# Expert stage: merging of dispatched rows moved one group ahead on the Vector engine, with scatter row ids split into a four-deep staging ring and a two-deep scatter buffer

A Trainium2 kernel in raw Bass, reviewed for correctness before it was run.

## The reference

~~~python
import numpy as np
import jax
import jax.numpy as jnp
def _softmax(x, axis=-1):
    return jax.nn.softmax(x, axis=axis)
def _gelu(x):
    return jax.nn.gelu(x, approximate=True)
def _silu(x):
    return jax.nn.silu(x)
def _sigmoid(x):
    return jax.nn.sigmoid(x)
def _layernorm(x, axis=-1, eps=1e-05):
    m = jnp.mean(x, axis=axis, keepdims=True)
    v = jnp.var(x, axis=axis, keepdims=True)
    return (x - m) / jnp.sqrt(v + eps)
def _scatter_add(tgt, idx, src, axis=0):
    return tgt.at[idx].add(src)
def _segment_sum(src, seg, n):
    return jax.ops.segment_sum(src, seg, n)
kernel_name = 'mk_adaln_d1_jaxref_r8_ac5a52'
def setup_inputs(seed: int=0):
    np.random.seed(seed)
    _w = jnp.asarray
    def _L0_attn_setup():
        import jax, jax.numpy as jnp
        import numpy as np
        import math
        DIM = 128
        H = 16
        D = 64
        M = 64
        B = 1
        N = 256
        def _orf_omega(key):
            blocks = []
            n_blocks = (M + D - 1) // D
            for i in range(n_blocks):
                G = jax.random.normal(jax.random.fold_in(key, i), (D, D), dtype=jnp.float32)
                Q, _ = jnp.linalg.qr(G)
                blocks.append(Q.T)
            return jnp.concatenate(blocks, axis=0)[:M]
        def _phi(x, omega):
            proj = jnp.einsum('bhnd,md->bhnm', x, omega)
            norm = 0.5 * jnp.sum(x * x, axis=-1, keepdims=True)
            return jnp.exp(proj - norm) / math.sqrt(M)
        def _heads(t):
            b, n, _ = t.shape
            return t.reshape(b, n, H, D).transpose(0, 2, 1, 3)
        key = jax.random.key(seed)
        ks = jax.random.split(key, 7)
        inner = H * D
        x = jax.random.normal(ks[0], (B, N, DIM), dtype=jnp.float32)
        omega = _orf_omega(ks[1])
        wq = jax.random.normal(ks[2], (inner, DIM), dtype=jnp.float32) * 0.02
        wk = jax.random.normal(ks[3], (inner, DIM), dtype=jnp.float32) * 0.02
        wv = jax.random.normal(ks[4], (inner, DIM), dtype=jnp.float32) * 0.02
        wo = jax.random.normal(ks[5], (DIM, inner), dtype=jnp.float32) * 0.02
        bo = jnp.zeros((DIM,), dtype=jnp.float32)
        return {'x': x, 'omega': omega, 'wq': wq, 'wk': wk, 'wv': wv, 'wo': wo, 'bo': bo}
    _L0_attn_in = _L0_attn_setup()
    def _L0_ffn_setup():
        import math
        import jax, jax.numpy as jnp
        import numpy as np
        K = 2
        CAP_FACTOR = 1.0
        EPS = 1e-09
        key = jax.random.key(seed)
        ks = jax.random.split(key, 6)
        B, S, D, H, E = (4, 256, 128, 512, 8)
        x = jax.random.normal(ks[0], (B, S, D), jnp.float32)
        wg = jax.random.normal(ks[1], (D, E), jnp.float32) * 0.02
        w1 = jax.random.normal(ks[2], (E, D, H), jnp.float32) * 0.02
        b1 = jnp.zeros((E, H), jnp.float32)
        w2 = jax.random.normal(ks[3], (E, H, D), jnp.float32) * 0.02
        b2 = jnp.zeros((E, D), jnp.float32)
        return {'x': x, 'wg': wg, 'w1': w1, 'b1': b1, 'w2': w2, 'b2': b2}
    _L0_ffn_in = _L0_ffn_setup()
    _L0_c = _w((lambda *s: np.random.randn(*s).astype(np.float32) * 0.05)(4, 128))
    _L0_wmod = _w((lambda *s: np.random.randn(*s).astype(np.float32) * 0.05)(128, 6 * 128) * 128 ** (-0.5))
    _d = {'L0_attn_x': _L0_attn_in['x'], 'L0_attn_omega': _L0_attn_in['omega'], 'L0_attn_wq': _L0_attn_in['wq'], 'L0_attn_wk': _L0_attn_in['wk'], 'L0_attn_wv': _L0_attn_in['wv'], 'L0_attn_wo': _L0_attn_in['wo'], 'L0_attn_bo': _L0_attn_in['bo'], 'L0_ffn_wg': _L0_ffn_in['wg'], 'L0_ffn_w1': _L0_ffn_in['w1'], 'L0_ffn_b1': _L0_ffn_in['b1'], 'L0_ffn_w2': _L0_ffn_in['w2'], 'L0_ffn_b2': _L0_ffn_in['b2'], 'L0_c': _L0_c, 'L0_wmod': _L0_wmod}
    _x0 = _d['L0_attn_x']
    _d['L0_attn_x'] = jax.random.normal(jax.random.fold_in(jax.random.key(seed), 1), (4, 1024, 128), dtype=_x0.dtype)
    del _x0
    return _d
def reference(L0_attn_x, L0_attn_omega, L0_attn_wq, L0_attn_wk, L0_attn_wv, L0_attn_wo, L0_attn_bo, L0_ffn_wg, L0_ffn_w1, L0_ffn_b1, L0_ffn_w2, L0_ffn_b2, L0_c, L0_wmod):
    def _L0_attn_ref(x, omega, wq, wk, wv, wo, bo):
        import jax, jax.numpy as jnp
        import numpy as np
        import math
        DIM = 128
        H = 16
        D = 64
        M = 64
        B = 1
        N = 256
        def _orf_omega(key):
            blocks = []
            n_blocks = (M + D - 1) // D
            for i in range(n_blocks):
                G = jax.random.normal(jax.random.fold_in(key, i), (D, D), dtype=jnp.float32)
                Q, _ = jnp.linalg.qr(G)
                blocks.append(Q.T)
            return jnp.concatenate(blocks, axis=0)[:M]
        def _phi(x, omega):
            proj = jnp.einsum('bhnd,md->bhnm', x, omega)
            norm = 0.5 * jnp.sum(x * x, axis=-1, keepdims=True)
            return jnp.exp(proj - norm) / math.sqrt(M)
        def _heads(t):
            b, n, _ = t.shape
            return t.reshape(b, n, H, D).transpose(0, 2, 1, 3)
        b, n, _ = x.shape
        q = _heads(x @ wq.T)
        k = _heads(x @ wk.T)
        v = _heads(x @ wv.T)
        phi_q = _phi(q, omega)
        phi_k = _phi(k, omega)
        kv = jnp.einsum('bhnm,bhnd->bhnmd', phi_k, v)
        kv_cumsum = jnp.cumsum(kv, axis=2)
        k_cumsum = jnp.cumsum(phi_k, axis=2)
        out = jnp.einsum('bhnm,bhnmd->bhnd', phi_q, kv_cumsum)
        z = 1.0 / (jnp.einsum('bhnm,bhnm->bhn', phi_q, k_cumsum) + 1e-06)
        out = out * z[..., None]
        out = out.transpose(0, 2, 1, 3).reshape(b, n, H * D)
        return out @ wo.T + bo
    def _L0_ffn_ref(x, wg, w1, b1, w2, b2):
        import math
        import jax, jax.numpy as jnp
        import numpy as np
        K = 2
        CAP_FACTOR = 1.0
        EPS = 1e-09
        B, S, D = x.shape
        E = wg.shape[1]
        xt = x.reshape(-1, D)
        N = xt.shape[0]
        cap = int(math.ceil(CAP_FACTOR * K * N / E))
        logits = xt.astype(jnp.float32) @ wg.astype(jnp.float32)
        scores = jax.nn.softmax(logits, axis=-1)
        gvals, gidx = jax.lax.top_k(scores, K)
        gvals = gvals / jnp.clip(gvals.sum(-1, keepdims=True), EPS)
        offset = jnp.zeros((E,), jnp.int32)
        pos_l, keep_l = ([], [])
        for kk in range(K):
            m = jax.nn.one_hot(gidx[:, kk], E, dtype=jnp.int32)
            loc = jnp.cumsum(m, axis=0) - 1 + offset[None, :]
            offset = offset + m.sum(axis=0)
            pos = jnp.take_along_axis(loc, gidx[:, kk:kk + 1], axis=1)[:, 0]
            keep = pos < cap
            pos_l.append(jnp.where(keep, pos, 0))
            keep_l.append(keep)
        pos = jnp.stack(pos_l, axis=1)
        keep = jnp.stack(keep_l, axis=1)
        gvals = gvals * keep
        e_flat = gidx.reshape(-1)
        p_flat = pos.reshape(-1)
        kmask = keep.reshape(-1).astype(x.dtype)
        x_rep = jnp.repeat(xt, K, axis=0)
        disp = jnp.zeros((E, cap, D), x.dtype).at[e_flat, p_flat].add(x_rep * kmask[:, None])
        h = jax.nn.gelu(jnp.einsum('ecd,edh->ech', disp, w1) + b1[:, None, :], approximate=False)
        y = jnp.einsum('ech,ehd->ecd', h, w2) + b2[:, None, :]
        yk = y[e_flat, p_flat]
        w = gvals.reshape(-1).astype(x.dtype)
        out = (yk * w[:, None]).reshape(N, K, D).sum(axis=1)
        return out.reshape(B, S, D)
    x = L0_attn_x
    mod = (_silu(L0_c) @ L0_wmod).reshape(L0_c.shape[0], 6, 1, -1)
    sa, ca, ga, sb, cb, gb = (mod[:, 0], mod[:, 1], mod[:, 2], mod[:, 3], mod[:, 4], mod[:, 5])
    ga = (2 * (ga >= 0) - 1) * jnp.maximum(jnp.abs(ga), 0.25)
    gb = (2 * (gb >= 0) - 1) * jnp.maximum(jnp.abs(gb), 0.25)
    h = _layernorm(x, axis=-1) * (1 + ca) + sa
    x = x + ga * _L0_attn_ref(h, L0_attn_omega, L0_attn_wq, L0_attn_wk, L0_attn_wv, L0_attn_wo, L0_attn_bo)
    h = _layernorm(x, axis=-1) * (1 + cb) + sb
    x = x + gb * _L0_ffn_ref(h, L0_ffn_wg, L0_ffn_w1, L0_ffn_b1, L0_ffn_w2, L0_ffn_b2)
    return x
_drawn_inputs = setup_inputs
def setup_inputs(seed=0):
    import zlib
    import numpy as np
    out = dict(_drawn_inputs(seed))
    spreads = {'L0_attn_bo': (0.0, 0.32), 'L0_ffn_b1': (0.0, 0.8), 'L0_ffn_b2': (0.0, 0.465)}
    factors = {'L0_attn_omega': 8.0,
     'L0_attn_wq': 8.0,
     'L0_attn_wk': 8.0,
     'L0_attn_wv': 8.0,
     'L0_attn_wo': 8.0,
     'L0_ffn_wg': 3.209,
     'L0_ffn_w1': 6.043,
     'L0_ffn_w2': 5.489}
    for name, (base, spread) in spreads.items():
        noise = np.random.default_rng([zlib.crc32(name.encode()), seed]).standard_normal(out[name].shape)
        drawn = base * np.exp(spread * noise) if base else spread * noise
        out[name] = jnp.asarray(drawn.astype(out[name].dtype))
    for name, factor in factors.items():
        out[name] = (out[name] * factor).astype(out[name].dtype)
    return out
~~~

## The kernel before

This version passed the check below.

Parts that the change does not touch are left out, as marked.

~~~python
from contextlib import ExitStack
import concourse.bass as bass
from concourse import mybir
F32 = mybir.dt.float32
F32R = mybir.dt.float32r
BF16 = mybir.dt.bfloat16
I32 = mybir.dt.int32
U32 = mybir.dt.uint32
ALU = mybir.AluOpType
ACT = mybir.ActivationFunctionType
AX = mybir.AxisListType.X
P = 128
def build(nc, x, omega, wq, wk, wv, wo, bo, wg, w1, b1, w2, b2, cond, wmod, out):
    B, S, D = x.shape
    M, DH = omega.shape
    HD = wq.shape[0]
    H = HD // DH
    NP = H // 2
    E, _, HID = w1.shape
    KH = HID // P
    N = B * S
    NCH = N // P
    CPB = S // P
    SHIFT = CPB.bit_length() - 1
    CAP = (2 * N + E - 1) // E
    NSL = E * CAP // P
    TPE = CAP // P
    GS = 4
    NG = NSL // GS
    RW = D + 3
    BLANK = 8
    VW = DH + 1
    PW = 2 * VW
    SKIP = 200000
    FEATURE_SCALE = float(M) ** -0.5
    assert D == P and DH == 64 and M == 64 and E == 8 and CAP % (GS * P) == 0 and HD == 1024
    dispatched = nc.dram_tensor("dispatched", [2 * E * CAP, RW], F32, kind="Internal").ap()
    y_rows = nc.dram_tensor("y_rows", [2 * N, D], F32, kind="Internal").ap()
    with ExitStack() as ctx:
        def sb(name, shape, dt=F32):
            return ctx.enter_context(nc.sbuf_tensor(name, shape, dt))
        sems = {}
        def sem(name):
            if name not in sems:
                sems[name] = ctx.enter_context(nc.semaphore(name))
            return sems[name]
        def times(count, most=None):
            if not isinstance(count, int):
                return count
            return max(count, 0) if most is None else min(max(count, 0), most)
# ... lines 51 to 58 left out
        causal = sb("causal", [P, 4, P])
        keep = sb("keep", [P, NCH], U32)
        sa_col = sb("sa_col", [P, B + 1])
        ca_col = sb("ca_col", [P, B + 1])
# ... lines 63 to 83 left out
        psum = [ctx.enter_context(nc.psum_tensor(f"bank{i}", [P, 512], F32)) for i in range(8)]
# ... lines 85 to 103 left out
        def first_moments(dve, n):
            dve.wait_ge(sem("xn_ready"), n)
            moments(dve, "ln1", x_sb[:, bass.ds(n * D, D)], st1, mv1, var1, n + 1)
        def first_norm(dve, n, par):
            dve.wait_ge(sem("hT_in"), times(n - 1))
            dve.wait_ge(sem("ln1_rstd"), n + 1)
            dve.tensor_scalar(xn[par][:], x_sb[:, bass.ds(n * D, D)], mv1[:, 0:1], rs1[:, 0:1],
                              ALU.subtract, ALU.mult).then_inc(sem("xn_ready"), 1)
        def setup():
            with ExitStack() as tmp:
                def tsb(name, shape, dt=F32):
                    return tmp.enter_context(nc.sbuf_tensor(name, shape, dt))
# ... lines 116 to 126 left out
                with nc.Block() as block:
                    @block.sync
                    def _(sp):
# ... lines 130 to 148 left out
                        for i in range(2 * N // (P * BLANK)):
                            sp.dma_start(y_rows[i * P * BLANK:(i + 1) * P * BLANK, :].rearrange("(p r) d -> p (r d)", p=P),
                                         blank[0][:].rearrange("p r d -> p (r d)")[:, 0:BLANK * D]).then_inc(sem("y_zeroed"), 16)
                    @block.scalar
# ... lines 153 to 164 left out
                    def _(pool):
# ... lines 166 to 175 left out
                        pool.wait_ge(sem("p_chain"), 5)
                        nc.gpsimd.memset(blank[1][:, :, D:D + 1], float(SKIP)).then_inc(sem("blank_ready"), 1)
                        nc.gpsimd.tensor_copy(tri[:], causal[:, 0, :]).then_inc(sem("tables"), 1)
                        nc.gpsimd.memset(ones[:], 1.0).then_inc(sem("tables"), 1)
# ... lines 180 to 289 left out
        WEIGHTS = [(k, half) for k in ("q", "pq", "k", "v", "pk") for half in range(2)]
        setup()
        def attention():
            with ExitStack() as tmp:
                def tsb(name, shape, dt=F32):
                    return tmp.enter_context(nc.sbuf_tensor(name, shape, dt))
# ... lines 296 to 326 left out
                pair = tsb("pair", [P, 2])
                best = tsb("best", [P, E], U32)
                best_f = tsb("best_f", [P, 2])
                hot = tsb("hot", [P, 2 * E], BF16)
                place = tsb("place", [P, 2 * E])
                over = tsb("over", [P, 2 * E])
                slot_f = tsb("slot_f", [P, 2])
                slot = [tsb(f"slot{i}", [P, 2], I32) for i in range(2)]
                TURNS = {0: ["q0", "k0", "pq0", "pk0", "v0"], 1: ["q1", "k1", "pq1", "pk1", "v1"],
                         2: ["tk0", "tk1", "a0", "a2"], 3: ["tq0", "tq1", "a1", "a3"],
                         4: ["attT0", "o0", "o2"], 5: ["attT1", "o1", "o3"],
                         6: ["kv0", "kv1", "kv2"], 7: ["h2T", "lg", "rank", "wo", "hT"]}
                BANK = {k: b for b, ks in TURNS.items() for k in ks}
                BEFORE = {k: ks[i - 1] for ks in TURNS.values() for i, k in enumerate(ks)}
# ... lines 341 to 348 left out
                def live(c, ahead=0):
                    return not isinstance(c, int) or 0 <= c + ahead < NCH
                with nc.Block() as block:
                    @block.tensor
                    def _(pe):
                        def project(kind, c, par):
                            if kind[:-1] == "q":
                                pe.wait_ge(sem(f"v{kind[-1]}_out"), times(c + 1))
                            else:
                                pe.wait_ge(sem(BEFORE[kind] + "_out"), c + 2)
                            o = psum[BANK[kind]][:]
                            w, half = kind[:-1], int(kind[-1])
                            cols = slice(half * 512, (half + 1) * 512)
                            pe.matmul(o, h_hi[par][:], wT_hi[w][:, cols], start=True, stop=False)
                            pe.matmul(o, h_hi[par][:], wT_lo[w][:, cols], start=False, stop=False)
                            pe.matmul(o, h_lo[par][:], wT_hi[w][:, cols], start=False, stop=True).then_inc(sem(kind + "_in"), 1)
                        def features_T(kind, c, par):
                            k, half = kind[1], int(kind[2])
                            if half:
                                pe.wait_ge(sem(f"t{k}0_out"), c + 1)
# ... lines 369 to 387 left out
                        def attend(g, c, par):
# ... lines 389 to 391 left out
                            else:
                                pe.wait_ge(sem(f"o{g - 2}_out"), c + 1)
                            pe.wait_ge(sem("state_kept" if par == 0 else "kv2_out"), times(c + 1 - par))
                            for z in range(2):
                                pe.wait_ge(sem(f"a{g // 2 * 2 + z}_out"), c + 1)
# ... lines 397 to 423 left out
                        def step(c, par):
# ... lines 425 to 430 left out
                            if last:
                                pe.wait_ge(sem("hT_out"), times(c + 2, NCH))
                                pe.wait_ge(sem("h2_ready"), c - 1)
                                pe.transpose(psum[7][:, 0:P], h2_cur[par][:, 0:D], ident[:]).then_inc(sem("h2T_in"), 1)
# ... lines 435 to 462 left out
                            if tail:
                                if last:
                                    pe.wait_ge(sem("rank_out"), c - 1)
                                else:
                                    pe.wait_ge(sem("hT_out"), times(c + 2, NCH))
                                pe.wait_ge(sem("attT0_out"), c)
                                pe.wait_ge(sem("attT1_out"), c)
# ... lines 470 to 486 left out
                            if live(c, 2):
                                if tail:
                                    pe.wait_ge(sem("wo_out"), c)
                                else:
                                    pe.wait_ge(sem("hT_out"), times(c + 2))
                                pe.wait_ge(sem("xn_ready"), c + 3)
                                pe.transpose(psum[7][:, 0:P], xn[par][:], ident[:]).then_inc(sem("hT_in"), 1)
# ... lines 494 to 500 left out
                    def _(act):
                        def step(c, par):
# ... lines 503 to 515 left out
                            def exps(k):
                                act.wait_ge(sem(f"p{k}0_out"), c + 2)
                                act.wait_ge(sem(f"p{k}1_out"), c + 2)
                                act.wait_ge(sem("tq1_in" if k == "q" else "kv2_in"), times(c))
                                act.activation(phi[k][nxt][:], expo[k][:], ACT.Exp).then_inc(sem(f"phi_{k}_ready"), 1)
                            last = live(c, -2)
# ... lines 522 to 543 left out
                            if front:
                                exps("q")
                                exps("k")
                                for half in range(2):
                                    act.wait_ge(sem(f"v{half}_in"), c + 2)
                                    act.wait_ge(sem("kv2_in"), times(c))
                                    act.copy(v_sb[nxt][:, half * 8:half * 8 + 8, 0:DH],
                                             psum[half][:].rearrange("p (h d) -> p h d", d=DH)).then_inc(sem(f"v{half}_out"), 1)
                            if live(c, 2):
# ... lines 553 to 555 left out
                                apart(act)
                                act.activation(h_full[:], psum[7][:, 0:P], ACT.Identity, bias=sa_col[:, bass.ds(b, 1)],
                                               scale=ca_col[:, bass.ds(b, 1)])
                                act.wait_ge(sem("v1_in"), times(c + 1))
                                apart(act)
                                act.activation(h_hi[par][:], psum[7][:, 0:P], ACT.Identity, bias=sa_col[:, bass.ds(b, 1)],
                                               scale=ca_col[:, bass.ds(b, 1)]).then_inc(sem("hT_out"), 1)
                        on_steps(act, step)
                    @block.vector
                    def _(dve):
                        def step(c, par):
# ... lines 567 to 609 left out
                            def choose():
                                n = c - 1
                                dve.wait_ge(sem(f"sent{par}"), times(32 * ((c - 2) >> 1)))
                                dve.wait_ge(sem("lg_out"), n)
                                apart(dve)
# ... lines 615 to 646 left out
                            def find_slots():
# ... lines 648 to 651 left out
                                dve.wait_ge(sem("slot_step"), 5 * n - 3)
                                dve.scalar_tensor_tensor(out=place[:], in0=over[:], scalar=float(SKIP), in1=place[:],
                                                         op0=ALU.mult, op1=ALU.add).then_inc(sem("slot_step"), 1)
                                dve.wait_ge(sem("slot_step"), 5 * n - 2)
# ... lines 656 to 660 left out
                            if back and par == 0:
                                dve.wait_ge(sem("kv2_out"), c)
                                st = state[par][:].bitcast(U32)
                                dve.tensor_scalar(st, st, keep[:, bass.ds(c, 1)], None, ALU.bitwise_and)\
                                   .then_inc(sem("state_kept"), 2)
                            if isinstance(c, int) and c == 0:
                                dve.wait_ge(sem("later_loads"), 16 * 6)
                            if front:
# ... lines 669 to 688 left out
                            if tail:
                                dve.wait_ge(sem("x2_ready"), times(c - 1))
                                dve.wait_ge(sem("wo_in"), c)
                                dve.tensor_tensor(upd[0][:], psum[7][:, 0:D], bo_b[:], ALU.add).then_inc(sem("wo_out"), 1)
# ... lines 693 to 715 left out
                    def _(pool):
# ... lines 717 to 723 left out
                                pool.tensor_tensor(mag[:], g, sgn[:], ALU.mult).then_inc(sem("gate_step"), 1)
                                pool.wait_ge(sem("gate_step"), 5 * m + 3)
                                pool.tensor_scalar(mag[:], mag[:], 0.25, None, ALU.max).then_inc(sem("gate_step"), 1)
                                pool.wait_ge(sem("gate_step"), 5 * m + 4)
                                pool.tensor_tensor(g, sgn[:], mag[:], ALU.mult).then_inc(sem("gate_step"), 1)
                                pool.wait_ge(sem("gate_step"), 5 * m + 5)
                        def step(c, par):
                            nxt = 1 - par
                            if live(c, -2):
                                pool.wait_ge(sem("slot_ready"), c - 1)
                                apart(pool)
                                for k in range(2):
                                    pool.indirect_dma_start(
                                        out=dispatched[:, :], in_=h2_cur[par][:], in_offset=None,
                                        out_offset=bass.IndirectOffsetOnAxis(ap=slot[par][:, k:k + 1].bitcast(U32), axis=0),
                                        bounds_check=2 * E * CAP - 1, oob_is_err=False).then_inc(sem(f"sent{par}"), 16)
                            if live(c, 3):
                                rstd(pool, "ln1", var1, rs1, c + 4)
                            if live(c, -1):
                                n = c - 1
                                b = n >> SHIFT
                                xs = x_sb[:, bass.ds(n * D, D)]
                                pool.wait_ge(sem("wo_out"), c)
                                apart(pool)
                                pool.tensor_tensor(upd[1][:], upd[0][:], ga_b[:, bass.ds(b * D, D)], ALU.mult).then_inc(sem("norm2_step"), 1)
                                pool.wait_ge(sem("norm2_step"), 3 * c - 2)
                                apart(pool)
                                pool.tensor_tensor(x2_now[:], xs, upd[1][:], ALU.add).then_inc(sem("x2_ready"), 1)
                                pool.wait_ge(sem("x2_ready"), c)
                                apart(pool)
                                pool.tensor_copy(xs, x2_now[:])
                                rstd(pool, "ln2", var2, rs2, c)
                                pool.wait_ge(sem("ln2_rstd"), c)
                                apart(pool)
                                pool.tensor_scalar(xn2[:], x2_now[:], mv2[:, 0:1], rs2[:, 0:1], ALU.subtract, ALU.mult).then_inc(sem("norm2_step"), 1)
                                pool.wait_ge(sem("norm2_step"), 3 * c - 1)
                                apart(pool)
                                pool.tensor_tensor(xm2[:], xn2[:], cb_b[:, bass.ds(b * D, D)], ALU.mult).then_inc(sem("norm2_step"), 1)
                                pool.wait_ge(sem("norm2_step"), 3 * c)
                                pool.wait_ge(sem(f"sent{nxt}"), times(32 * (n >> 1)))
                                pool.wait_ge(sem("h2T_in"), times(c - 2))
                                apart(pool)
                                pool.tensor_copy(h2_cur[nxt][:, D:D + 1], token[:, bass.ds(n, 1)])
                                pool.tensor_tensor(h2_cur[nxt][:, 0:D], xm2[:], sb_b[:, bass.ds(b * D, D)], ALU.add).then_inc(sem("h2_ready"), 1)
                            if isinstance(c, int) and c == -2:
                                for i in range(2):
                                    pool.memset(v_sb[i][:, :, DH:VW], 1.0)
                                    pool.memset(state[i][:], 0.0).then_inc(sem("state_zeroed"), 1)
                                pool.wait_ge(sem("state_zeroed"), 2)
                            if isinstance(c, int) and c == -1:
                                bound_gates()
                            if isinstance(c, int) and c == 1:
                                pool.wait_ge(sem("dispatched_blank"), 16 * (2 * E * CAP // (P * BLANK)))
                        on_steps(pool, step)
                        for par in range(2):
                            pool.wait_ge(sem(f"sent{par}"), 16 * NCH)
                    @block.sync
                    def _(sp):
                        for e in range(2):
                            sp.dma_start(w1_nat[e][:], w1_rows[e * P:(e + 1) * P, :]).then_inc(sem(f"w1_in{e}"), 16)
                            sp.dma_start(w2_sb[e][:], w2_rows[:, e * KH:(e + 1) * KH, :]).then_inc(sem(f"w2_in{e}"), 16)
        KV_PAIRS = [(0, 1, 2), (3, 4, 5), (6, 7)]
        h2_cur = [sb(f"h2_cur{i}", [P, RW]) for i in range(2)]
        attention()
        def experts():
            with ExitStack() as tmp:
                def tsb(name, shape, dt=F32):
                    return tmp.enter_context(nc.sbuf_tensor(name, shape, dt))
                GW = GS * P
                region = [[tsb(f"region{k}_{i}", [P, GS, RW]) for i in range(2)] for k in range(2)]
                rows = [tsb(f"rows{i}", [P, GS, RW]) for i in range(2)]
                rowsT_hi = [tsb(f"rowsT_hi{i}", [P, GW], F32R) for i in range(2)]
                rowsT_lo = [tsb(f"rowsT_lo{i}", [P, GW], F32R) for i in range(2)]
                hidden = [tsb(f"hidden{i}", [P, KH, GW]) for i in range(2)]
                y_sb = [tsb(f"y_sb{i}", [P, GS, D]) for i in range(2)]
                row_id = [tsb(f"row_id{i}", [P, GS], I32) for i in range(4)]
                w1_hi = [tsb(f"w1_hi{i}", [P, HID], F32R) for i in range(2)]
                w1_lo = [tsb(f"w1_lo{i}", [P, HID], F32R) for i in range(2)]
                second = tsb("second", [P, NSL])
                slot_weight = [tsb(f"slot_weight{i}", [P, GS]) for i in range(4)]
                slot_rows = dispatched.rearrange("(a p) d -> p a d", p=P)
                GPE = TPE // GS
                BODY = 2 * GPE
                def on_groups(eng, step):
                    for j in range(BODY):
                        step(j, j, j // GPE)
                    with eng.Fori(1, NG // BODY - 1) as i:
                        for j in range(BODY):
                            step(i * BODY + j, j, i * 2 + j // GPE)
                    for j in range(BODY):
                        step(NG - BODY + j, j, E - 2 + j // GPE)
                def at_least(n, least):
                    return not isinstance(n, int) or n >= least
                def exists(e):
                    return not isinstance(e, int) or e < E
                with nc.Block() as block:
                    @block.sync
                    def _(sp):
                        def step(g, j, e):
                            par, w = j % 2, j // GPE
                            sp.wait_ge(sem("rows_ready"), times(g - 1))
                            for k in range(2):
                                sp.dma_start(region[k][par][:], slot_rows[:, bass.ds(g * GS + k * NSL, GS), :])\
                                  .then_inc(sem(f"region_in{par}"), 16)
                            if j % GPE == 0 and at_least(e, 1) and exists(e + 1):
                                sp.wait_ge(sem("w1_split"), e)
                                sp.dma_start(w1_nat[1 - w][:], w1_rows[bass.ds((e + 1) * P, P), :]).then_inc(sem(f"w1_in{1 - w}"), 16)
                        on_groups(sp, step)
                    @block.gpsimd
                    def _(pool):
                        def scatter(g, j, par):
                            pool.wait_ge(sem("y_out"), g + 1)
                            apart(pool)
                            for t in range(GS):
                                pool.indirect_dma_start(
                                    out=y_rows[:, :], out_offset=bass.IndirectOffsetOnAxis(ap=row_id[j][:, t:t + 1].bitcast(U32), axis=0),
                                    in_=y_sb[par][:, t, :], in_offset=None, bounds_check=2 * N - 1, oob_is_err=False,
                                ).then_inc(sem(f"y_stored{par}"), 16)
                        pool.wait_ge(sem("y_zeroed"), 16 * (2 * N // (P * BLANK)))
                        on_groups(pool, lambda g, j, e: scatter(g, j, j % 2))
                        for par in range(2):
                            pool.wait_ge(sem(f"y_stored{par}"), NG // 2 * 16 * GS)
                    @block.tensor
                    def _(pe):
                        def down(g, par, w):
                            pe.wait_ge(sem(f"w2_in{w}"), times(((g >> 2) + 1) * 16))
                            pe.wait_ge(sem("hid3_out"), g + 1)
                            pe.wait_ge(sem("y_out"), times(g - 1))
                            for t in range(GS):
                                for k in range(KH):
                                    mm = pe.matmul(psum[6 + par][:, t * D:(t + 1) * D], hidden[par][:, k, t * P:(t + 1) * P],
                                                   w2_sb[w][:, k, :], start=(k == 0), stop=(k == KH - 1))
                            mm.then_inc(sem("y_in"), 1)
                        def step(g, j, e):
                            par, w = j % 2, j // GPE
                            pe.wait_ge(sem("rows_ready"), g + 1)
                            pe.wait_ge(sem("rowsT_split"), times(g - 1))
                            for t in range(GS):
                                mm = pe.transpose(psum[par][:, t * P:(t + 1) * P], rows[par][:, t, 0:D], ident[:])
                            mm.then_inc(sem("rowsT_in"), 1)
                            if at_least(g, 2):
                                down(g - 2, par, 1 - w)
                            pe.wait_ge(sem("rowsT_split"), g + 1)
                            pe.wait_ge(sem("w1_split"), e + 1)
                            for k in range(KH):
                                pe.wait_ge(sem(f"hid{k}_out"), g)
                                o, ks = psum[2 + k][:], slice(k * P, (k + 1) * P)
                                pe.matmul(o, w1_hi[w][:, ks], rowsT_hi[par][:], start=True, stop=False)
                                pe.matmul(o, w1_lo[w][:, ks], rowsT_hi[par][:], start=False, stop=False)
                                pe.matmul(o, w1_hi[w][:, ks], rowsT_lo[par][:], start=False, stop=True).then_inc(sem(f"hid{k}_in"), 1)
                        on_groups(pe, step)
                        down(NG - 2, 0, 1)
                        down(NG - 1, 1, 1)
                    @block.scalar
                    def _(act):
                        def step(g, j, e):
                            par = j % 2
                            act.wait_ge(sem("rowsT_in"), g + 1)
                            act.wait_ge(sem("hid3_in"), times(g - 1))
                            act.copy(rowsT_hi[par][:], psum[par][:]).then_inc(sem("rowsT_hi_done"), 1)
                            act.wait_ge(sem("y_in"), times(g - 1))
                            for k in range(KH):
                                act.wait_ge(sem(f"hid{k}_in"), g + 1)
                                apart(act)
                                act.activation(hidden[par][:, k, :], psum[2 + k][:], ACT.Gelu,
                                               bias=b1_col[:, bass.ds(e * KH + k, 1)]).then_inc(sem(f"hid{k}_out"), 1)
                            if j % GPE == 1 and at_least(e, 1) and exists(e + 1):
                                w = j // GPE
                                act.wait_ge(sem("y_in"), g - 1)
                                act.dma_start(w2_sb[1 - w][:], w2_rows[:, bass.ds((e + 1) * KH, KH), :]).then_inc(sem(f"w2_in{1 - w}"), 16)
                        on_groups(act, step)
                    @block.vector
                    def _(dve):
                        def split_w1(e, w, g):
                            dve.wait_ge(sem(f"w1_in{w}"), ((e >> 1) + 1) * 16)
                            dve.wait_ge(sem("hid3_in"), times(g))
                            dve.tensor_copy(w1_hi[w][:], w1_nat[w][:]).then_inc(sem("w1_hi_done"), 1)
                            dve.wait_ge(sem("w1_hi_done"), e + 1)
                            dve.tensor_tensor(w1_lo[w][:], w1_nat[w][:], w1_hi[w][:].bitcast(F32), ALU.subtract).then_inc(sem("w1_split"), 1)
                        def merge(g, j, par):
                            dve.wait_ge(sem(f"region_in{par}"), ((g >> 1) + 1) * 32)
                            dve.wait_ge(sem("rowsT_in"), times(g - 1))
                            apart(dve)
                            of = second[:, bass.ds(g * GS, GS)]
                            dve.tensor_tensor(slot_weight[j][:], region[1][par][:, :, D + 2], of, ALU.mult).then_inc(sem("merge_step"), 1)
                            dve.wait_ge(sem("merge_step"), g + 2)
                            dve.tensor_tensor(slot_weight[j][:], slot_weight[j][:], region[0][par][:, :, D + 1], ALU.add)
                            apart(dve)
                            for t in range(GS):
                                ins = dve.scalar_tensor_tensor(out=rows[par][:, t, :], in0=region[1][par][:, t, :],
                                                               scalar=second[:, bass.ds(g * GS + t, 1)],
                                                               in1=region[0][par][:, t, :], op0=ALU.mult, op1=ALU.add)
                            ins.then_inc(sem("rows_ready"), 1)
                            dve.wait_ge(sem("rows_ready"), g + 1)
                            if at_least(g, 4):
                                dve.wait_ge(sem(f"y_stored{par}"), ((g - 2) >> 1) * 16 * GS)
                            apart(dve)
                            dve.scalar_tensor_tensor(out=row_id[j][:], in0=second[:, bass.ds(g * GS, GS)], scalar=float(N),
                                                     in1=rows[par][:, :, D], op0=ALU.mult, op1=ALU.add).then_inc(sem("ids_ready"), 1)
                        def y_out(g, j, par, e):
                            dve.wait_ge(sem("y_in"), g + 1)
                            dve.wait_ge(sem(f"y_stored{par}"), times((g >> 1) * 16 * GS))
                            dve.tensor_tensor(y_sb[par][:], psum[6 + par][:].rearrange("p (t d) -> p t d", d=D),
                                              b2_b[:, bass.ds(e * D, D)].unsqueeze(1).to_broadcast([P, GS, D]), ALU.add)\
                               .then_inc(sem("y_sum"), 1)
                            dve.wait_ge(sem("y_sum"), g + 1)
                            dve.tensor_tensor(y_sb[par][:], y_sb[par][:], slot_weight[j][:].unsqueeze(2).to_broadcast([P, GS, D]), ALU.mult)\
                               .then_inc(sem("y_out"), 1)
                        dve.tensor_tensor(second[:].rearrange("p (e t) -> p e t", t=TPE),
                                          slot_number[:].rearrange("p (e t) -> p e t", t=TPE),
                                          taken[:, 0:E].unsqueeze(2).to_broadcast([P, E, TPE]), ALU.is_gt).then_inc(sem("merge_step"), 1)
                        dve.wait_ge(sem("merge_step"), 1)
                        def step(g, j, e):
                            par, w = j % 2, j // GPE
                            merge(g, j, par)
                            dve.wait_ge(sem("rowsT_hi_done"), g + 1)
                            dve.tensor_tensor(rowsT_lo[par][:], psum[par][:], rowsT_hi[par][:].bitcast(F32), ALU.subtract).then_inc(sem("rowsT_split"), 1)
                            if j % GPE == 1 and exists(e + 1):
                                split_w1(e + 1, 1 - w, g - 1)
                            if at_least(g, 2):
                                y_out(g - 2, (j + 2) % 4, par, e - 1)
                        split_w1(0, 0, 0)
                        on_groups(dve, step)
                        y_out(NG - 2, 2, 0, E - 1)
                        y_out(NG - 1, 3, 1, E - 1)
        experts()
        def combine():
            with ExitStack() as tmp:
                def tsb(name, shape, dt=F32):
                    return tmp.enter_context(nc.sbuf_tensor(name, shape, dt))
                y = [[tsb(f"y{k}_{b}", [P, CPB, D]) for b in range(B)] for k in range(2)]
                y_v = y_rows.rearrange("(a p) d -> p a d", p=P)
                with nc.Block() as block:
                    @block.sync
                    def _(sp):
                        for b in range(B):
                            for k in range(2):
                                sp.dma_start(y[k][b][:], y_v[:, k * NCH + b * CPB:k * NCH + (b + 1) * CPB, :])\
                                  .then_inc(sem(f"y_loaded{b}"), 16)
                        for b in range(B):
                            if b < B - 1:
                                sp.wait_ge(sem("out_ready"), b + 1)
                            else:
                                sp.wait_ge(sem("combine_step"), 2 * B + 1)
                            sp.dma_start(out_v[:, b * CPB:(b + 1) * CPB, :],
                                         x_sb[:, b * CPB * D:(b + 1) * CPB * D].rearrange("p (c d) -> p c d", d=D)).then_inc(sem("out_stored"), 16)
                        sp.wait_ge(sem("out_stored"), 16 * B)
                    @block.vector
                    def _(dve):
                        for b in range(B):
                            y0, y1 = y[0][b][:], y[1][b][:]
                            dve.wait_ge(sem(f"y_loaded{b}"), 32)
                            dve.tensor_tensor(y0, y0, y1, ALU.add).then_inc(sem("combine_step"), 1)
                            dve.wait_ge(sem("combine_step"), 2 * b + 1)
                            dve.tensor_tensor(y0, y0, gb_b[:, b * D:(b + 1) * D].unsqueeze(1).to_broadcast([P, CPB, D]),
                                              ALU.mult).then_inc(sem("combine_step"), 1)
                        xs = x_sb[:, (B - 1) * CPB * D:B * CPB * D].rearrange("p (c d) -> p c d", d=D)
                        dve.wait_ge(sem("combine_step"), 2 * B)
                        dve.tensor_tensor(xs, xs, y[0][B - 1][:], ALU.add).then_inc(sem("combine_step"), 1)
                    @block.gpsimd
                    def _(pool):
                        for b in range(B - 1):
                            xs = x_sb[:, b * CPB * D:(b + 1) * CPB * D].rearrange("p (c d) -> p c d", d=D)
                            pool.wait_ge(sem("combine_step"), 2 * b + 2)
                            pool.tensor_tensor(xs, xs, y[0][b][:], ALU.add).then_inc(sem("out_ready"), 1)
        combine()
_INS = ["L0_attn_x", "L0_attn_omega", "L0_attn_wq", "L0_attn_wk", "L0_attn_wv", "L0_attn_wo", "L0_attn_bo",
        "L0_ffn_wg", "L0_ffn_w1", "L0_ffn_b1", "L0_ffn_w2", "L0_ffn_b2", "L0_c", "L0_wmod"]
_OUTS = [((4, 1024, 128), "float32")]
def kernel(**inputs):
    import numpy as _np
    import concourse.bacc as _bacc
    from concourse import mybir as _mybir
    from concourse.bass_utils import run_bass_kernel_spmd as _run
    nc = _bacc.Bacc("TRN2", target_bir_lowering=False, num_devices=1)
    arrays, args = {}, []
    for name in _INS:
        a = _np.ascontiguousarray(inputs[name])
        arrays[f"in_{name}_dram"] = a
        args.append(nc.dram_tensor(f"in_{name}_dram", a.shape, _mybir.dt.from_np(a.dtype), kind="ExternalInput").ap())
    for i, (shape, dtype) in enumerate(_OUTS):
        dt = _mybir.dt.from_np(_np.dtype(dtype))
        args.append(nc.dram_tensor(f"out_{i}_dram", shape, dt, kind="ExternalOutput").ap())
    build(nc, *args)
    r = _run(nc, [arrays], core_ids=[0])
    got = tuple(r.results[0][f"out_{i}_dram"] for i in range(len(_OUTS)))
    return got[0]
~~~

## The change

The Vector engine should prepare group g+1's merged rows during step g, ahead of the output work for group g-2, so that TensorE finds its next transposes ready. Row ids are first computed into a ring of four `slot_id` tiles. They are copied into one of two `row_id` tiles when the group's output is formed, under the wait that already protects `y_sb`. This takes the wait on old scatters out of the merge path, and a wait on `y_out` protects the four-deep rings instead.

~~~diff
--- before.py
+++ after.py
@@ -795,9 +795,10 @@
                 rowsT_hi = [tsb(f"rowsT_hi{i}", [P, GW], F32R) for i in range(2)]
                 rowsT_lo = [tsb(f"rowsT_lo{i}", [P, GW], F32R) for i in range(2)]
                 hidden = [tsb(f"hidden{i}", [P, KH, GW]) for i in range(2)]
                 y_sb = [tsb(f"y_sb{i}", [P, GS, D]) for i in range(2)]
-                row_id = [tsb(f"row_id{i}", [P, GS], I32) for i in range(4)]
+                slot_id = [tsb(f"slot_id{i}", [P, GS], I32) for i in range(4)]
+                row_id = [tsb(f"row_id{i}", [P, GS], I32) for i in range(2)]
                 w1_hi = [tsb(f"w1_hi{i}", [P, HID], F32R) for i in range(2)]
                 w1_lo = [tsb(f"w1_lo{i}", [P, HID], F32R) for i in range(2)]
                 second = tsb("second", [P, NSL])
                 slot_weight = [tsb(f"slot_weight{i}", [P, GS]) for i in range(4)]
@@ -830,18 +831,18 @@
                                 sp.dma_start(w1_nat[1 - w][:], w1_rows[bass.ds((e + 1) * P, P), :]).then_inc(sem(f"w1_in{1 - w}"), 16)
                         on_groups(sp, step)
                     @block.gpsimd
                     def _(pool):
-                        def scatter(g, j, par):
+                        def scatter(g, par):
                             pool.wait_ge(sem("y_out"), g + 1)
                             apart(pool)
                             for t in range(GS):
                                 pool.indirect_dma_start(
-                                    out=y_rows[:, :], out_offset=bass.IndirectOffsetOnAxis(ap=row_id[j][:, t:t + 1].bitcast(U32), axis=0),
+                                    out=y_rows[:, :], out_offset=bass.IndirectOffsetOnAxis(ap=row_id[par][:, t:t + 1].bitcast(U32), axis=0),
                                     in_=y_sb[par][:, t, :], in_offset=None, bounds_check=2 * N - 1, oob_is_err=False,
                                 ).then_inc(sem(f"y_stored{par}"), 16)
                         pool.wait_ge(sem("y_zeroed"), 16 * (2 * N // (P * BLANK)))
-                        on_groups(pool, lambda g, j, e: scatter(g, j, j % 2))
+                        on_groups(pool, lambda g, j, e: scatter(g, j % 2))
                         for par in range(2):
                             pool.wait_ge(sem(f"y_stored{par}"), NG // 2 * 16 * GS)
                     @block.tensor
                     def _(pe):
@@ -903,8 +904,9 @@
                         def merge(g, j, par):
                             dve.wait_ge(sem(f"region_in{par}"), ((g >> 1) + 1) * 32)
                             dve.wait_ge(sem("rowsT_in"), times(g - 1))
                             apart(dve)
+                            dve.wait_ge(sem("y_out"), times(g - 3))
                             of = second[:, bass.ds(g * GS, GS)]
                             dve.tensor_tensor(slot_weight[j][:], region[1][par][:, :, D + 2], of, ALU.mult).then_inc(sem("merge_step"), 1)
                             dve.wait_ge(sem("merge_step"), g + 2)
                             dve.tensor_tensor(slot_weight[j][:], slot_weight[j][:], region[0][par][:, :, D + 1], ALU.add)
@@ -914,16 +916,15 @@
                                                                scalar=second[:, bass.ds(g * GS + t, 1)],
                                                                in1=region[0][par][:, t, :], op0=ALU.mult, op1=ALU.add)
                             ins.then_inc(sem("rows_ready"), 1)
                             dve.wait_ge(sem("rows_ready"), g + 1)
-                            if at_least(g, 4):
-                                dve.wait_ge(sem(f"y_stored{par}"), ((g - 2) >> 1) * 16 * GS)
                             apart(dve)
-                            dve.scalar_tensor_tensor(out=row_id[j][:], in0=second[:, bass.ds(g * GS, GS)], scalar=float(N),
+                            dve.scalar_tensor_tensor(out=slot_id[j][:], in0=second[:, bass.ds(g * GS, GS)], scalar=float(N),
                                                      in1=rows[par][:, :, D], op0=ALU.mult, op1=ALU.add).then_inc(sem("ids_ready"), 1)
                         def y_out(g, j, par, e):
                             dve.wait_ge(sem("y_in"), g + 1)
                             dve.wait_ge(sem(f"y_stored{par}"), times((g >> 1) * 16 * GS))
+                            dve.tensor_copy(row_id[par][:], slot_id[j][:])
                             dve.tensor_tensor(y_sb[par][:], psum[6 + par][:].rearrange("p (t d) -> p t d", d=D),
                                               b2_b[:, bass.ds(e * D, D)].unsqueeze(1).to_broadcast([P, GS, D]), ALU.add)\
                                .then_inc(sem("y_sum"), 1)
                             dve.wait_ge(sem("y_sum"), g + 1)
@@ -934,15 +935,17 @@
                                           taken[:, 0:E].unsqueeze(2).to_broadcast([P, E, TPE]), ALU.is_gt).then_inc(sem("merge_step"), 1)
                         dve.wait_ge(sem("merge_step"), 1)
                         def step(g, j, e):
                             par, w = j % 2, j // GPE
-                            merge(g, j, par)
                             dve.wait_ge(sem("rowsT_hi_done"), g + 1)
                             dve.tensor_tensor(rowsT_lo[par][:], psum[par][:], rowsT_hi[par][:].bitcast(F32), ALU.subtract).then_inc(sem("rowsT_split"), 1)
                             if j % GPE == 1 and exists(e + 1):
                                 split_w1(e + 1, 1 - w, g - 1)
+                            if not isinstance(g, int) or g + 1 < NG:
+                                merge(g + 1, (j + 1) % 4, 1 - par)
                             if at_least(g, 2):
                                 y_out(g - 2, (j + 2) % 4, par, e - 1)
+                        merge(0, 0, 0)
                         split_w1(0, 0, 0)
                         on_groups(dve, step)
                         y_out(NG - 2, 2, 0, E - 1)
                         y_out(NG - 1, 3, 1, E - 1)
~~~

## The check

The check is the build for the chip, then a run in the instruction-level simulator with its race detector on. The run must end, and the outputs must be finite and agree with the reference within bounds. The ways it can end:

A. it passes
B. a data race: two accesses to the same memory (SBUF, PSUM or DRAM) that nothing orders, a PSUM bank conflict among them
C. a semaphore race: a wait that different increments can meet, or an increment or clear that is not ordered with a wait and can change what the wait sees
D. deadlock or hang: instructions wait on each other for ever, whether the build finds the cycle, the simulator stops, or the run times out
E. NaN or inf turns up in an output or on the way
F. wrong values: finite, but they differ from the reference by more than the check allows
G. a read of memory that was never written or still holds another tile's data, or an access out of bounds
H. the build refuses the kernel: no space, an operand or instruction that the hardware rules do not allow, or a check of the builder such as low-precision accumulation
I. the chip stops the program with an error

## The review, before the run

Sizes used here: NG = 16, GS = 4, GPE = 2, BODY = 4. Static groups are 0–3, the loop runs i = 1, 2 for groups 4–11, and static groups 12–15 follow.

**Trip coverage.** `merge(0, 0, 0)` runs before the loop, and step g runs `merge(g + 1, (j + 1) % 4, 1 - par)`. Static step 3 merges group 4, the loop merges 5–12, and the tail merges 13–15. `g + 1 < NG` stops group 16. Every group is merged once and in order, so `merge_step >= g + 2` and `rows_ready >= g + 1` still match one increment per merge. The largest dynamic slice of `second` inside the loop is group 12, columns 48–51 of 64.

**`slot_weight` and `slot_id` rings.** Merge of g+1 overwrites the entry last read by `y_out(g-3)`. The new wait is `dve.wait_ge(sem("y_out"), times(g - 3))`, which for argument g+1 means `y_out >= g-2`. `y_out(g-3)` ran at step g-1 and brings the count to exactly g-2. The wait is therefore sufficient, and it cannot block on the `y_out(g-2)` that comes later in the same step. The `slot_id` copy precedes the multiply that increments `y_out`, so it is covered too. `times` clamps the early values to 0.

**`slot_id` write to copy.** Nothing waits on `ids_ready`. The copy for group n comes two steps after its merge. In between, the engine waits on its own later increments (`merge_step`, `rows_ready` or `y_sum`). The unchanged code already relies on a later Vector completion covering earlier instructions, as with `ins.then_inc(sem("rows_ready"), 1)` on the last of four row writes. The final calls use indices 2 and 3, which are 14 % 4 and 15 % 4.

**`row_id[par]`.** The copy follows `y_stored{par} >= (g >> 1) * 64`. Before group g there were g >> 1 scatters of that parity, each four DMAs of 16, so all are complete. Scatter g waits on `y_out >= g + 1`, incremented after the copy. The removed wait on scatter g-4 is no longer needed, because Pool does not read `slot_id`.

**`rows` and `region`.** Merge g+1 rewrites `rows[1-par]` after `rowsT_in >= g`, so the transpose of g-1 is finished. The id computation of g-1, which also reads `rows`, lies before merge g's own `merge_step` wait. SP loads region g+1 once `rows_ready >= g`, which merge g-1 supplied earlier. The `region_in` targets still equal 32 per group of that parity.

**Deadlock.** At step g, `rowsT_hi_done >= g+1` needs `rows_ready >= g+1`, given by the previous step. `split_w1` at step g needs `hid3_in >= g-1`, and TensorE finished that before transposing g. SP's `w1_split >= e` at step 2e was met at Vector step 2e-3 (or by the initial split). `y_out(g-2)` needs `down(g-2)`, which needs `y_out >= g-3`. No cycle appears, including at groups 0, 1, 14 and 15.

**PSUM.** TensorE rewrites `psum[par]` only after `rowsT_split >= g-1`. ScalarE reads before the Vector engine through `rowsT_hi_done`. Banks 6 and 7 keep the `y_in`/`y_out` handshake. Earlier merges do not loosen these waits.

**Numerics and space.** The int32 ids come from fp32 arithmetic, exact below 2^24 according to the Trainium skill's "VectorE: DVE Perf Modes". Valid ids are below 8192 and the skip values are a few hundred thousand at most. Net SBUF growth is two 16-byte-wide tiles.

**Least trusted place.** The new `y_out` wait stands after `apart(dve)`, directly before an instruction with a dynamic slice, and the body of `apart` is not shown. The old `y_out` already put two dynamic waits directly before a dynamic `b2_b` slice, so the form has a precedent that built and ran. The same-engine `slot_id` hand-over comes second.

Chances: A 89%, B 4%, C 1%, D 2%, E 0.5%, F 1.5%, G 0.5%, H 1%, I 0.5%.

Forecast: A

## The result

The version passed the check.

## An earlier try

An earlier version of this change failed with a data race:

~~~text
RaceCondition: Single-core race (core 0)
WRITE(slot_weight1) without proper synchronization with prior op READ(slot_weight1) which is DVE instruction #1951, but this WRITE is only synchronized with DVE instructions through #1950.
Prior Instruction I-5775 : DVE TensorTensor wait:S[y_sum]>=2 out=[dt.float32@y_sb1_set:[[512, 128], [1, 512]]] in=[dt.float32@y_sb1_set:[[512, 128], [1, 512]], dt.float32@slot_weight1_set:[[4, 128], [1, 4], [0, 128]]] op=AluOpType.mult  update:S[y_out]++1
Current Instruction I-5796 : DVE TensorTensor out=[dt.float32@slot_weight1_set:[[4, 128], [1, 4]]] in=[dt.float32@region1_1_set+130:[[524, 128], [131, 4]], dt.float32@second_set:R[DVE_tmp_5801][[64, 128], [1, 4]]] op=AluOpType.mult  update:S[merge_step]++1
~~~

From that version to this one:

~~~diff
--- before.py
+++ after.py
@@ -899,18 +899,19 @@
                             dve.wait_ge(sem(f"w1_in{w}"), ((e >> 1) + 1) * 16)
                             dve.wait_ge(sem("hid3_in"), times(g))
                             dve.tensor_copy(w1_hi[w][:], w1_nat[w][:]).then_inc(sem("w1_hi_done"), 1)
                             dve.wait_ge(sem("w1_hi_done"), e + 1)
                             dve.tensor_tensor(w1_lo[w][:], w1_nat[w][:], w1_hi[w][:].bitcast(F32), ALU.subtract).then_inc(sem("w1_split"), 1)
                         def merge(g, j, par):
                             dve.wait_ge(sem(f"region_in{par}"), ((g >> 1) + 1) * 32)
                             dve.wait_ge(sem("rowsT_in"), times(g - 1))
                             apart(dve)
+                            dve.wait_ge(sem("y_out"), times(g - 3))
                             of = second[:, bass.ds(g * GS, GS)]
                             dve.tensor_tensor(slot_weight[j][:], region[1][par][:, :, D + 2], of, ALU.mult).then_inc(sem("merge_step"), 1)
                             dve.wait_ge(sem("merge_step"), g + 2)
                             dve.tensor_tensor(slot_weight[j][:], slot_weight[j][:], region[0][par][:, :, D + 1], ALU.add)
                             apart(dve)
                             for t in range(GS):
                                 ins = dve.scalar_tensor_tensor(out=rows[par][:, t, :], in0=region[1][par][:, t, :],
                                                                scalar=second[:, bass.ds(g * GS + t, 1)],
                                                                in1=region[0][par][:, t, :], op0=ALU.mult, op1=ALU.add)
~~~

## Which parts matter

Each of these was run through the same check:

- the change without its part at lines 907 to 921 (from `of = second[:, bass.ds(g * GS, GS)]`) of the kernel before: was refused by the build ("IndexError: list index out of range /   line 950, in _: on_groups(dve, step) /   line 810, in on_groups: step(j, j, j // GPE)")

## Why

**Four-deep rings.** `merge(g + 1, …)` now runs in step g, and `y_out(g-3)`, the last reader of the same `slot_weight` entry, runs in step g-1. In the kernel before, the merge of group n came two steps after that reader. Between them stood another `y_out`, whose `y_sum` wait covered the read. Moving the merge removed that slack.

The earlier try decides this point. Its reader waits `S[y_sum]>=2`, and `y_out` waits for g + 1, so it is `y_out(1)`. The next write to `slot_weight1` is the merge of group 5, at the start of the loop, as its register-held `second` offset agrees. The detector found the write ordered only "through #1950", one instruction short of the read.

Reading the code explains why merge 4 was not reported. Step 3 runs `split_w1`, whose wait on `w1_hi_done` covers `y_out(0)`. Step 4 has no such self-wait.

The cure is `dve.wait_ge(sem("y_out"), times(g - 3))`. For group 5 it asks for 2, which `y_out(1)` supplies. With g - 4 it would ask for 1 and leave the same pair open. With g - 2 it would ask for 3. `y_out(2)`, which supplies 3, stands after `merge(5)` in step 4 on the same engine, so the engine would wait for its own later instruction. Neither variant was run.

**`slot_id`.** Group n is written in step n-1 and copied in step n+2. The next merge's `merge_step` wait lies between them. Group 15 has no later merge, and the `y_sum` wait of `y_out(13)` serves instead. The copy stands before the multiply that increments `y_out`, so the same new wait also protects the entry from reuse.

**`row_id`.** The copy follows `dve.wait_ge(sem(f"y_stored{par}"), times((g >> 1) * 16 * GS))`. Before group g there are g >> 1 scatters of that parity, each adding 64, so the count means all are complete. Pool reads after `y_out >= g + 1`, which comes after the copy. Copying before that wait could change ids under a running scatter (not run). The old `y_stored` wait in `merge` can go because Pool never reads `slot_id`.

**`rows` and `region`.** Merge g+1 rewrites `rows[1-par]` after `rowsT_in >= g`, which means the transposes of g-1 are done. Step g has already waited for `rowsT_hi_done >= g + 1`, so this wait cannot stall. SP's wait directly before the load of group g+1 is `rows_ready >= g`, and step g-2 gives that.

**Coverage.** `merge(0, 0, 0)` and the guard `g + 1 < NG` give one merge per group, so `merge_step >= g + 2` and the `region_in` targets still match.

**The run with a part left out.** Lines 907 to 921 still index `row_id[j]` there, while the list has two entries. `merge(2, 2, 0)` in static step 1 already exceeds it, which fits the IndexError raised from the static part of `on_groups`. This shows that the four-deep index in `merge` does not fit the shorter `row_id`. It says nothing about timing.

**Not settled.** No run isolates the removed `y_stored` wait, the place of the copy, or the order of `merge` before `y_out`. Those rest on counting and on the final pass. No speed figure is shown.

## On a chip

The pass shows the order and values that the simulator models; no chip run is shown. By the Trainium skill's "SBUF — State Buffer", a Vector copy inside SBUF that meets the 2-port conditions locks GpSimd out of the shared ports while it runs, so the new `row_id` copy may delay Pool's descriptor generation; that affects time only. Whether the write that the detector flagged in the earlier try would have damaged data on silicon is not shown.

## The review in hindsight

The forecast was right. The deciding step was the ring paragraph: "`y_out(g-3)` ran at step g-1 and brings the count to exactly g-2. The wait is therefore sufficient, and it cannot block on the `y_out(g-2)` that comes later in the same step." It checked the wait from both sides, and the earlier try shows that this is exactly where the change breaks without the line.

One step was miscounted. The review says "The copy for group n comes two steps after its merge". The merge of group n is in step n-1 and `y_out(n)` in step n+2, so the distance is three steps. The conclusion stands, since a `merge_step` or `y_sum` wait lies between them either way.

The place named least trusted was the position of the new wait after `apart(dve)`. The run shows that this position builds and works. The value of the wait was the more delicate matter, and the review had already closed it.

## What to carry to other kernels

When a producer moves one step earlier in a software pipeline, recount the distance from the last reader of each ring entry to the next writer, even when both are on one engine. The earlier try shows that the detector asks for the write to be ordered after that reader even on one engine (here by a semaphore wait), and a reading of the code suggests that an incidental self-wait on some trips can hide the gap until a trip without one. Work the new wait out with numbers from both sides: it must cover the last reader, and, where the waiting engine itself supplies the count, an earlier instruction in its code order must do so. When a ring is split into a staging ring and a shorter live buffer, change every index that used the old depth; the run with a part left out stopped in the build for this.
